# A change to a kernel

A Trainium2 kernel in raw Bass. Each change is traced through the code before it is run; then its result is given, and at the end why.

## The inputs

From the reference program:

~~~python
kernel_name = 'mk_decoder_preln_d1_seqx_r2_9cd521'
~~~

The reference program's inputs, by name, type and shape:

~~~text
x: float32 [2, 2048, 512]
ctx_1024: float32 [2, 77, 512]
mask_BxS2_ik0: int32 [2, 77]
L0_attn_Wq: float32 [1024, 512]
L0_attn_Wk: float32 [1024, 512]
L0_attn_Wv: float32 [1024, 512]
L0_attn_Wo: float32 [512, 1024]
L0_attn_rel_bias: float32 [32, 16]
L0_xattn_Wq: float32 [512, 512]
L0_xattn_bq: float32 [512]
L0_xattn_Wk: float32 [512, 512]
L0_xattn_bk: float32 [512]
L0_xattn_Wv: float32 [512, 512]
L0_xattn_bv: float32 [512]
L0_xattn_Wo: float32 [512, 512]
L0_xattn_bo: float32 [512]
L0_ffn_routing_token: float32 [512]
L0_ffn_gamma_light: float32 [512]
L0_ffn_w1_light: float32 [512, 256]
L0_ffn_b1_light: float32 [256]
L0_ffn_w2_light: float32 [256, 512]
L0_ffn_b2_light: float32 [512]
L0_ffn_gamma_heavy: float32 [512]
L0_ffn_w1_heavy: float32 [512, 2048]
L0_ffn_b1_heavy: float32 [2048]
L0_ffn_w2_heavy: float32 [2048, 512]
L0_ffn_b2_heavy: float32 [512]
~~~

## The kernel

This version passes the check below. Parts that the changes do not touch are left out, as marked.

~~~python
import math
from contextlib import ExitStack
import concourse.bass as bass
from concourse import mybir
F32 = mybir.dt.float32
F32R = mybir.dt.float32r
I32 = mybir.dt.int32
U32 = mybir.dt.uint32
ALU = mybir.AluOpType
ACT = mybir.ActivationFunctionType
AX = mybir.AxisListType
P = 128
NB, S, D = 2, 2048, 512
H, DK = 16, 64
INNER = H * DK
KT = D // P
NT = S // P
# ... lines 18 to 28 left out
PT_RING = 4
BLOCKS = S // 512
LOOKBACK = 2 * P
# ... lines 32 to 42 left out
    a, b, _ = near
# ... lines 44 to 56 left out
PART = QW // P
# ... lines 58 to 75 left out
CD, CL, CH, CK = 512, 77, 16, 32
CM = CD // P
HPT = P // CK
# ... lines 79 to 83 left out
        homes = {n: inner.enter_context(nc.sbuf_tensor(n, dims, F32R))
                 for n, dims in (("xn_hi", [P, KT, S]), ("xn_lo", [P, KT, S]), ("stacks", [P, 2, 4, S]))}
    for name, dims, dt in (("wo", [P, INNER // P, D], F32), ("wk2", [P, KT, CD], F32), ("wv2", [P, KT, CD], F32),
                           ("wo_hi", [P, INNER // P, D], F32R), ("wo_lo", [P, INNER // P, D], F32R),
                           ("k2", [P, NB, CM, HPT * CL], F32), ("v2", [CL, NB, CD], F32), ("ctx", [P, 2, INNER // P, P], F32),
                           ("x", [P, 4, D], F32), ("bq", [P, CM], F32), ("bo", [P, D], F32), ("spare", [P, 92], F32),
                           ("ctx_hi", [P, 2, INNER // P, P], F32R), ("ctx_lo", [P, 2, INNER // P, P], F32R),
                           ("t3_hi", [P, 2, KT, P], F32R), ("t3_lo", [P, 2, KT, P], F32R), ("wo2_hi", [P, KT, CD], F32R)):
        homes[name] = c.enter_context(nc.sbuf_tensor("both_" + name, dims, dt))
# ... lines 93 to 102 left out
def attention(nc, io, scr, homes):
    with ExitStack() as c:
        def sb(name, shape, dt=F32):
            return c.enter_context(nc.sbuf_tensor(name, shape, dt))
        def sem(name):
            return nc.alloc_semaphore(name)
# ... lines 109 to 129 left out
        ident = sb("ident", [P, P])
# ... lines 131 to 133 left out
        part = sb("part", [P, PART])
# ... lines 135 to 138 left out
        x_in, xn = [v_head[:, i, :, :].rearrange("p t e -> p (t e)").rearrange("p (a d) -> p a d", d=D) for i in range(2)]
# ... lines 140 to 145 left out
        ps = c.enter_context(nc.psum_tensor("ps", [P, 8, 512], F32))
        SC, PV, PB, MX = 0, 4, 5, 6
        wo, wo_hi, wo_lo, wq2, wk2, wv2, enc, bv, bk, k2, v2, ctx, x, bq = [
# ... lines 149 to 151 left out
        def max_bank(n, qt, pair):
            early = isinstance(n, int) and n < 0
# ... lines 154 to 187 left out
        def parts(n):
            inside = not isinstance(n, int)
            carry = inside or n > 0
            own = inside or n >= 0
# ... lines 192 to 194 left out
        def has_max(n, g):
            _, own, nxt, _ = parts(n)
            return own if g <= LAST_MAX else nxt
        @block.gpsimd
        def _(pool):
# ... lines 200 to 219 left out
            def head(n, k, side):
                carry, own, nxt, prep = parts(n)
# ... lines 222 to 247 left out
        def _(sp):
# ... lines 249 to 286 left out
            def fill(m, side):
# ... lines 288 to 296 left out
                for tb in range(BLOCKS):
                    cols = slice(tb * 512, (tb + 1) * 512)
                    own = slice(LOOKBACK + tb * 512, LOOKBACK + (tb + 1) * 512)
# ... lines 300 to 329 left out
            def head(n, side, h_next=None, h_weights=None, reload=False):
                carry, own, nxt, prep = parts(n)
                early = isinstance(n, int) and n == -1
# ... lines 333 to 407 left out
        def _(pe):
# ... lines 409 to 469 left out
            def score(side, st, half, kind):
# ... lines 471 to 532 left out
            def head(n, k, side):
                carry, own, nxt, prep = parts(n)
# ... lines 535 to 590 left out
        def _(act):
# ... lines 592 to 636 left out
            def exp(n, k, side, st):
# ... lines 638 to 642 left out
                sc = ps[:, SC + 2 * (st % 2):SC + 2 * (st % 2) + 2, :].rearrange("p a n -> p (a n)")
                if st in NEAR_STEPS:
                    act.wait_ge(s["biased"], n * N_NEAR + NEAR_STEPS.index(st) + 1)
                for a, z, which in segments(st):
                    if which == "near":
                        ins = act.activation(probs[:, st % PT_RING, a:z], near_s[:, st % 2, 0:z - a], ACT.Exp)
                    else:
                        bias = {"before": far_bias[:, side, 1:2], "after": far_bias[:, side, 0:1]}[which]
                        ins = act.activation(probs[:, st % PT_RING, a:z], sc[:, a:z], ACT.Exp, bias=bias)
# ... lines 652 to 672 left out
            def head(n, k, side):
                carry, own, nxt, prep = parts(n)
# ... lines 675 to 710 left out
            for piece in range(2):
                at = slice(piece * KT, (piece + 1) * KT)
                act.copy(wo_hi[:, at, :], wo[:, at, :]).then_inc(s["wo_hi"], 1)
        @block.vector
        def _(dve):
# ... lines 716 to 756 left out
            def largest(n, side, g, pair):
                late, qt = max_tile(g)
                m = n + 1 if late else n
                at = NT * 2 * m + 2 * qt + pair
# ... lines 761 to 768 left out
            def near(n, k, side, st):
# ... lines 770 to 775 left out
                sc = ps[:, SC + 2 * (st % 2):SC + 2 * (st % 2) + 2, :].rearrange("p a n -> p (a n)")[:, a:z]
# ... lines 777 to 795 left out
            def keys_out(b):
# ... lines 797 to 799 left out
                for hh in range(HPT):
                    r = slice(CK * hh, CK * hh + CK)
                    ins = dve.tensor_tensor(k2[r, b, :, hh * CL:(hh + 1) * CL], ps[r, MX, 0:CM * CL].rearrange("p (m c) -> p m c", c=CL),
# ... lines 803 to 807 left out
            def wo_low(piece):
                at = slice(piece * KT, (piece + 1) * KT)
                dve.wait_ge(s["wo_hi"], piece + 1)
                dve.tensor_tensor(wo_lo[:, at, :], wo[:, at, :], wo_hi[:, at, :].bitcast(F32), ALU.subtract).then_inc(s["wo_lo"], 1)
# ... lines 812 to 826 left out
            def head(n, k, side):
                carry, own, nxt, prep = parts(n)
# ... lines 829 to 875 left out
    return all_of(s)
def all_of(s):
    return [x for v in s.values() for x in (v if isinstance(v, tuple) else (v,))]
TB = 4
NTILES = NB * NT
NBLK = NTILES // TB
LIGHT = 256
# ... lines 883 to 889 stand in the diff
        def sem(name):
            return nc.alloc_semaphore("m_" + name)
        wo, wo_hi, wo_lo, wq2, k2, v2, ctx, x, bq, bo, ctx_hi, ctx_lo, t3_hi, t3_lo, wo2_hi = [
# ... lines 893 to 900 stand in the diff
        r3 = sb("r3", [P, 2, D])
# ... lines 902 to 907 stand in the diff
        stats = sb("stats", [P, 2, 6])
        mom = sb("mom", [P, 2, 2])
        rs, shift = sb("rs", [P, 2]), sb("shift", [P, 2])
        sq = sb("sq", [P, 2])
        junk, junk_v = sb("junk", [P, D]), sb("junk_v", [P, D])
        sdot = sb("sdot", [P, TB])
# ... lines 914 to 927 stand in the diff
        scr_r3 = scr["r3"].rearrange("(j p) d -> j p d", p=P)
        scr_xb = scr["xb"].rearrange("(j p) d -> j p d", p=P)
        scr_t3 = scr["t3"].rearrange("a p k (j n) -> a j p k n", n=P)
        LOADS_2 = [(wo2, "wo2")]
        ROWS_2 = [(bo, "bo"), (b2, "b2l"), (route, "route")]
# ... lines 933 to 935 left out
        def iterations(engine, iteration):
# ... lines 937 to 941 left out
            for j in range(NTILES - TB, NTILES + AGES - 1):
                iteration(j, j % TB, lambda age, j=j: j - age < NTILES, j + 1 < NTILES)
# ... lines 944 to 947 left out
        @block.sync
        def _(sp):
# ... lines 950 to 962 stand in the diff
                if here(3):
                    sp.wait_ge(s["r3"], j - 2)
                    sp.dma_start(scr_r3[j - 3], r3[:, other, :]).then_inc(s["r3_stored"][other], 16)
                    if a == 2:
                        sp.dma_start(scr["s"][(j - 6) // TB], sdot[:]).then_inc(s["s_stored"], 16)
                    sp.wait_ge(s["xb2"], j - 2)
                if more and (not isinstance(j, int) or j > 0):
                    sp.dma_start(x[:, (a + 1) % 4, :], rows_in[j + 1]).then_inc(s["x_in"][other], 16)
                if here(3):
                    sp.wait_ge(s["t3_lo"], j - 2)
                    sp.dma_start(scr_t3[0, j - 3], t3_hi[:, other, :, :].bitcast(F32)).then_inc(s["t3_stored"][other], 16)
                    sp.dma_start(scr_t3[1, j - 3], t3_lo[:, other, :, :].bitcast(F32)).then_inc(s["t3_stored"][other], 16)
                if here(2):
# ... lines 976 to 986 stand in the diff
            pool.memset(ident[:], 0.0).then_inc(s["zero"], 1)
            pool.wait_ge(s["zero"], 1)
            pool.affine_select(out=ident[:], in_=ident[:], compare_op=ALU.not_equal, fill=1.0, base=0,
                               pattern=[[-1, P]], channel_multiplier=1).then_inc(s["const"], 1)
            def keys_kept(b):
                for m in range(CM):
                    keys = k2[:, b, m, :].rearrange("p (h c) -> p h c", c=CL)
                    ins = pool.tensor_tensor(keys, keys, keep[:, b, :].unsqueeze(1).to_broadcast([P, HPT, CL]), ALU.mult)
# ... lines 995 to 1036 left out
        def _(pe):
# ... lines 1038 to 1051 left out
            def energies(j, a, pair):
# ... lines 1053 to 1059 left out
                for m in (2 * pair, 2 * pair + 1):
                    at, end = m * HPT * CL, (m + 1) * HPT * CL
                    cuts = [at] + [n for n in (512, 1024) if at < n < end] + [end]
                    for lo, hi in zip(cuts, cuts[1:]):
# ... lines 1064 to 1070 stand in the diff
                        pe.wait_ge(s["x1"], j)
                    terms = [(k, part, w) for k in range(INNER // P) for part, w in ((ctx_hi, wo_hi), (ctx_hi, wo_lo), (ctx_lo, wo_hi))]
                    for at, (k, part, w) in enumerate(terms):
                        mm = pe.matmul(ps[:, WO, :], part[:, a % 2, k, :], w[:, k, :], start=at == 0, stop=at == len(terms) - 1)
                    mm.then_inc(s["wo"], 1)
                for pair in range(CM // 2):
# ... lines 1077 to 1123 left out
        def _(act):
# ... lines 1125 to 1135 left out
            def iteration(j, a, here, more):
# ... lines 1137 to 1171 left out
                if here(1):
                    act.wait_ge(s["e2"], j)
                    et = e[:, 1 - a % 2, :, :]
                    act.activation(et, et, ACT.Exp, scale=CK ** -0.5).then_inc(s["ex"], 1)
                if here(0):
                    act.wait_ge(s["q2mm"], j + 1)
                    if known(j):
# ... lines 1179 to 1184 stand in the diff
            iterations(act, iteration)
# ... lines 1186 to 1194 stand in the diff
                st, mo, ep = (("st1", "mo1", "ep1"), ("st2", "mo2", "ep2"))[side]
                dve.bn_stats(stats[:, side, :], x[:, ring, :]).then_inc(s[st], 1)
                dve.wait_ge(s[st], count)
# ... lines 1198 to 1203 left out
            def iteration(j, a, here, more):
# ... lines 1205 to 1219 left out
                    dve.tensor_tensor(x[:, a, :], ps[:, WO, :], x[:, a, :], ALU.add).then_inc(s["x1"], 1)
# ... lines 1221 to 1226 left out
                    dve.tensor_scalar(r3[:, out, :], xn3[:, out, :], sq[:, 1:2], float(D) ** 0.5, ALU.mult, ALU.mult).then_inc(s["r3"], 1)
# ... lines 1228 to 1247 left out
                if here(2):
# ... lines 1249 to 1251 left out
                    dve.tensor_tensor(x[:, ring, :], ps[:, WO2, :], xb[:, ring, :], ALU.add).then_inc(s["x2"], 1)
                    dve.wait_ge(s["x2"], j - 1)
                    moments(ring, 1, j - 1)
                if here(1):
                    dve.wait_ge(s["ex"], j)
                    dve.tensor_reduce(sm[:], et, AX.X, ALU.add).then_inc(s["sm"], 1)
                    dve.wait_ge(s["sm"], j)
# ... lines 1259 to 1266 stand in the diff
N_ITERS, K_ROUTE, ROUTE_EPS = 50, 8.0, 0.1
LOWEST_EXP = -87.33654
LEVEL_BITS, LEVELS = 6, 5
# ... lines 1270 to 1284 stand in the diff
LIGHT_IN_STEP = LIGHT_IN_LEVEL * (LEVELS + 1)
LIGHT_AT_PLACE = {t: LIGHT_IN_STEP + 3 + i for i, t in enumerate(range(2, NT, 3))}
LIGHT_LAST = list(range(LIGHT_IN_STEP + 3 + len(LIGHT_AT_PLACE), NTILES))
# ... lines 1288 to 1311 stand in the diff
        w1_hi = sb("w1_hi", [P, KT, HEAVY], F32R)
        u = homes_of([("hidden", [P, LM, NB * S], F32)], [("w2_hi", [P, HM, D], F32R)])
        hidden, w2_hi = u["hidden"], u["w2_hi"]
        u = homes_of([("t3", [P, 2, 2, KT, TOKENS], F32R)], [("w2", [P, HM, D], F32)], [("w2_lo", [P, HM, D], F32R)])
        t3, w2, w2_lo = u["t3"], u["w2"], u["w2_lo"]
        u = homes_of([("rows", [P, S], F32), ("hits", [P, S], F32)],
                     [("turned_hi", [P, KT, NUM_HEAVY], F32R), ("turned_lo", [P, KT, NUM_HEAVY], F32R)])
        rows, hits, turned_hi, turned_lo = (u[n] for n in ("rows", "hits", "turned_hi", "turned_lo"))
# ... lines 1320 to 1330 stand in the diff
        tokens = sb("tokens", [P, 2, NT])
# ... lines 1332 to 1338 stand in the diff
        low = sb("low", [P, NB, NT])
        dif, ex = sb("dif", [P, NB, NT]), sb("ex", [P, NB, NT])
        neg_a = sb("neg_a", [P, NB])
        score, weight = sb("score", [P, NB, NT]), sb("weight", [P, NB, NT])
        kept = sb("kept", [P, NB, NT])
        base, level, found = (sb(n, [P, 1], I32) for n in ("base", "level", "found"))
        count, enough = sb("count", [P, 1]), sb("enough", [P, 1])
        own = sb("own", [P, P])
# ... lines 1347 to 1349 left out
        need = sb("need", [P, NB])
        gain = sb("gain", [P, NB, NT])
        what = sb("what", [P, NB, NT, 4], F32R)
# ... lines 1353 to 1376 stand in the diff
        out_tiles = out_rows.rearrange("(j p) d -> j p d", p=P)
        scr_xb = scr["xb"].rearrange("(j p) d -> j p d", p=P)
        scr_s = scr["s"].rearrange("(b q) p t -> b p q t", b=NB)
        def spread(ap):
            return ap.unsqueeze(2).to_broadcast([P, NB, NT])
        def released(engine, i):
            b, m = divmod(i, HM)
            if m == HM - 1:
                engine.wait_ge(s["ymm"], HT * (b + 1))
            else:
# ... lines 1387 to 1414 stand in the diff
                sp.dma_start(dst[:], io[name]).then_inc(s["weights"], 16)
            for j in range(4):
                xb_in(j)
            for dst, name in ROWS:
                sp.dma_start(dst[:], io[name].partition_broadcast(P)).then_inc(s["weights"], 16)
            sp.dma_start(w1[:], io["w1h"]).then_inc(s["w1_in"], 16)
            for j in range(NTILES):
# ... lines 1422 to 1426 left out
        def _(pool):
            pool.memset(ones[:], 1.0)
            pool.memset(zeros[:], 0.0)
            pool.memset(ident[:], 0.0).then_inc(s["zero"], 1)
            pool.wait_ge(s["zero"], 1)
            pool.affine_select(out=ident[:], in_=ident[:], compare_op=ALU.not_equal, fill=1.0, base=0,
                               pattern=[[-1, P]], channel_multiplier=1).then_inc(s["const"], 1)
# ... lines 1434 to 1440 stand in the diff
                for t in range(HT):
                    pool.indirect_dma_start(y[:, b, t, :], None, out_rows, bass.IndirectOffsetOnAxis(index[b][t][:, 0:1], 0)).then_inc(s["y_in"][b], 16)
            for b in range(NB):
                for t in range(HT):
                    pool.wait_ge(s["y"], HT * b + t + 1)
                    pool.indirect_dma_start(out_rows, bass.IndirectOffsetOnAxis(index[b][t][:, 0:1], 0), y[:, b, t, :], None).then_inc(s["scattered"], 16)
            pool.wait_ge(s["scattered"], 16 * NB * HT)
        @block.tensor
        def _(pe):
            pe.wait_ge(s["const"], 1)
            pe.wait_ge(s["top_own"], 1)
            pe.transpose(ps[0:1, 0, 0:P], top[:], ident[:]).then_inc(s["top_turned"], 1)
# ... lines 1453 to 1464 stand in the diff
                mm = pe.matmul(ps[:, 1 + q % 3, :], (wl1_hi, wl1_lo)[w][:, k, m * P:(m + 1) * P], t3[:, ch % 2, part, k, :],
                               start=at == 0, stop=at == len(HIDDEN_TERMS) - 1)
                if at == len(HIDDEN_TERMS) - 1:
                    mm.then_inc(s["hidden_mm"], 1)
# ... lines 1469 to 1479 stand in the diff
                pe.matmul(ps[:, 0, 0:1], own[:], sums[:], start=True, stop=True).then_inc(s["mm"], 1)
                for ch, m, at in hidden_of(i):
                    hidden_mm(ch, m, at)
            pe.wait_ge(s["neg_a"], 1)
            pe.matmul(ps[:, 0, 0:NB], ones[:], neg_a[:], start=True, stop=True).then_inc(s["neg_mm"], 1)
            for ch, m, at in hidden_of(N_ITERS):
                hidden_mm(ch, m, at)
# ... lines 1487 to 1531 left out
            def turn_rows(b, t):
                i = HT * b + t
                if t == 0:
                    pe.wait_ge(s["gathered"][b], 16 * HT)
                    if b:
                        pe.wait_ge(s["g"], HM * b)
                if t >= 2:
# ... lines 1539 to 1545 stand in the diff
                for t in hots_of(i):
                    hot_mm(1, t)
                if i >= TURN_FROM:
# ... lines 1549 to 1590 left out
        def _(act):
            act.preload_act_table_set("natural_log_exp_and_others")
            for i in range(N_ITERS):
                act.wait_ge(s["dif"], i + 1)
                act.activation(powers[:], arg[:], ACT.Exp, accum_out=sums[:]).then_inc(s["ex"], 1)
# ... lines 1596 to 1612 stand in the diff
            for n in range(GAMMA_PIECES):
                for k in range(KT):
                    piece = slice(n * 512, (n + 1) * 512)
                    act.activation(w1_hi[:, k, piece], w1[:, k, piece], ACT.Identity, scale=gamma[:, k:k + 1]).then_inc(s["gam"], 1)
            act.wait_ge(s["hidden_mm"], N_HIDDEN_MM)
# ... lines 1618 to 1645 left out
        def _(dve):
# ... lines 1647 to 1655 left out
            dve.tensor_reduce(top[:], s_half[:], AX.XY, ALU.max).then_inc(s["top_own"], 1)
            dve.tensor_scalar(scaled[:], s_half[:].rearrange("p h t -> p (h t)"), 1.0 / ROUTE_EPS, None, ALU.mult).then_inc(s["scaled"], 1)
            dve.wait_ge(s["top_turned"], 1)
            dve.tensor_reduce(top_row[:], ps[0:1, 0, 0:P].rearrange("o (b p) -> o b p", b=NB), AX.X, ALU.max).then_inc(s["top_row"], 1)
            dve.wait_ge(s["top_row"], 1)
            dve.tensor_scalar(top_wide[:].rearrange("o (b p) -> o b p", b=NB), top_row[:].unsqueeze(2).to_broadcast([1, NB, HALF]),
                              1.0 / ROUTE_EPS, 0.0, ALU.mult, ALU.min).then_inc(s["top_wide"], 1)
            dve.wait_ge(s["top_mm"], 1)
            dve.tensor_copy(lift[:], ps[:, 1, 0:1]).then_inc(s["lift"], 1)
            dve.wait_ge(s["scaled"], 1)
            dve.wait_ge(s["lift"], 1)
# ... lines 1667 to 1673 stand in the diff
                if j >= 4:
                    dve.wait_ge(s["light_stored"][j % 4], 16 * (j // 4))
                dve.tensor_tensor(light[:, j % 4, :], ps[:, 1 + j % 3, :], xb[:, j % 4, :], ALU.add).then_inc(s["light"], 1)
            for i in range(N_ITERS):
                dve.wait_ge(s["ahead"], i + 1)
                if i:
                    dve.wait_ge(s["logs"], i)
                dve.tensor_scalar(arg[:], ahead[:], log[:], 0.0, ALU.subtract, ALU.min).then_inc(s["dif"], 1)
                if i:
                    dve.tensor_tensor(lift[:], lift[:], log[:], ALU.add).then_inc(s["lift"], 1)
                    dve.wait_ge(s["lift"], i + 1)
# ... lines 1685 to 1695 stand in the diff
            dve.tensor_tensor(lift[:], lift[:], log[:], ALU.add).then_inc(s["lift"], 1)
            dve.wait_ge(s["lift"], N_ITERS + 1)
            for b in range(NB):
                first = slice(HALF * b, HALF * b + 1)
                ins = dve.tensor_scalar(neg_a[first, b:b + 1], lift[first, :], ROUTE_EPS, None, ALU.mult)
            ins.then_inc(s["neg_a"], 1)
            dve.wait_ge(s["s_max_in"], 32)
            dve.wait_ge(s["neg_mm"], 1)
            dve.tensor_tensor(low[:], s_max[:], spread(ps[:, 0, 0:NB]), ALU.subtract).then_inc(s["kept"], 1)
            dve.wait_ge(s["kept"], 1)
            dve.tensor_scalar(dif[:], low[:], 0.0, None, ALU.min).then_inc(s["arg"], 1)
            dve.wait_ge(s["arg"], 1)
            dve.tensor_scalar(kept[:], dif[:], LOWEST_EXP * ROUTE_EPS, None, ALU.is_ge).then_inc(s["kept"], 1)
            dve.wait_ge(s["kept"], 2)
            dve.wait_ge(s["sc1"], 1)
            dve.tensor_tensor(score[:], ex[:], kept[:], ALU.mult).then_inc(s["score"], 1)
# ... lines 1712 to 1735 left out
            for b in range(NB):
                first = slice(b * P // NB, b * P // NB + 1)
                ins = dve.tensor_copy(edge_own[first, b:b + 1], base[first, :].bitcast(F32))
# ... lines 1739 to 1761 left out
            for b in range(NB):
                ins = dve.tensor_tensor_scan(run[:, b, :], ps[:, 5, b * NT:(b + 1) * NT], zeros[:, b, :], 0.0, ALU.add, ALU.add)
# ... lines 1764 to 1779 left out
            for b in range(NB):
                ins = dve.tensor_tensor_scan(run[:, b, :], ps[:, 4, b * NT:(b + 1) * NT], zeros[:, b, :], 1.0, ALU.add, ALU.add)
# ... lines 1782 to 1796 left out
                dve.tensor_scalar(hot[:, i % 2, :], places[:], run[:, b, t:t + 1], None, ALU.is_equal).then_inc(s["hot"], 1)
# ... lines 1798 to 1800 left out
            def index_of(b):
# ... lines 1802 to 1804 left out
                dve.tensor_tensor(picked[:, b, :, :], parts4[:, b, :, 0:2], parts4[:, b, :, 2:4], ALU.add).then_inc(s["picked"], 1)
                dve.wait_ge(s["picked"], b + 1)
                for t in range(HT):
                    ins = dve.tensor_copy(index[b][t][:], picked[:, b, t, 0:1])
# ... lines 1809 to 1817 left out
                dve.tensor_tensor(w2_lo[:, m, :], w2[:, m, :], w2_hi[:, m, :].bitcast(F32), ALU.subtract).then_inc(s["w2_lo"], 1)
            def turned_low(b, t):
                dve.wait_ge(s["trt"], HT * b + t + 1)
                part = slice(t * P, (t + 1) * P)
                dve.tensor_tensor(turned_lo[:, :, part], ps[:, TURN + t % 2, :].rearrange("p (k n) -> p k n", k=KT),
                                  turned_hi[:, :, part].bitcast(F32), ALU.subtract).then_inc(s["trl"], 1)
            def values_low(i):
                dve.wait_ge(s["g_hi"], i + 1)
                if i >= G_RING:
                    released(dve, i - G_RING)
# ... lines 1828 to 1838 stand in the diff
                    light_out(LIGHT_AT_PLACE[t - 1])
            pairs_out(0)
            index_of(0)
# ... lines 1842 to 1869 left out
def clear(nc, sems):
    nc.clear_and_free_semaphores(sems)
    nc.all_engine_barrier()
def program(nc, io, out):
    scr = {}
    index = [[nc.alloc_sbuf_tensor(f"index{b}{t}", [P, 1], I32) for t in range(HT)] for b in range(NB)]
# ... lines 1876 to 1878 left out
    scr["rconst"] = nc.dram_tensor("scr_rconst", (H, 4), F32, kind="Internal").ap()
    scr["near"] = nc.dram_tensor("scr_near", (H, P, NEAR), F32, kind="Internal").ap()
    scr["v"] = nc.dram_tensor("scr_v", (NB, H, P, NT, DK), F32, kind="Internal").ap()
    scr["xn"] = nc.dram_tensor("scr_xn", (2, P, KT, S), F32, kind="Internal").ap()
    scr["ctx"] = nc.dram_tensor("scr_ctx", (NB, H, DK, S), F32, kind="Internal").ap()
    scr["inv"] = nc.dram_tensor("scr_inv", (QBLK, QW), F32, kind="Internal").ap()
    scr["neg"] = nc.dram_tensor("scr_neg", (QBLK, QW), F32, kind="Internal").ap()
    scr["t3"] = nc.dram_tensor("scr_t3", (2, P, KT, NB * S), F32, kind="Internal").ap()
    scr["xb"] = nc.dram_tensor("scr_xb", (NB * S, D), F32, kind="Internal").ap()
    scr["r3"] = nc.dram_tensor("scr_r3", (NB * S, D), F32, kind="Internal").ap()
    scr["s"] = nc.dram_tensor("scr_s", (NBLK, P, TB), F32, kind="Internal").ap()
# ... lines 1890 to 1897 stand in the diff
    from concourse import mybir as mb
    from concourse.bass_utils import run_bass_kernel_spmd
    nc = bacc.Bacc("TRN2", target_bir_lowering=False, num_devices=1)
# ... lines 1901 to 1910 left out
        "wo": tiles(a["L0_attn_Wo"].T),
        "wq2": tiles(a["L0_xattn_Wq"].T), "wk2": tiles(a["L0_xattn_Wk"].T),
        "wv2": tiles(a["L0_xattn_Wv"].T), "wo2": tiles(a["L0_xattn_Wo"].T),
# ... lines 1914 to 1919 left out
        "w1l": tiles(a["L0_ffn_w1_light"]), "b1l": columns(a["L0_ffn_b1_light"]),
# ... lines 1921 to 1930 left out
    io, feeds = {}, {}
    for name, arr in arrays.items():
        arr = np.ascontiguousarray(arr)
        feeds["in_" + name] = arr
        io[name] = nc.dram_tensor("in_" + name, arr.shape, mb.dt.from_np(arr.dtype), kind="ExternalInput").ap()
# ... lines 1936 to 1946 left out
    half = BUCKETS // 2
# ... lines 1948 to 1953 left out
~~~

## The check

Each version is built for the chip and then run in the instruction-level simulator with its race detector on. The run must end, and the outputs must be finite and agree with the reference within bounds. A version can fail by a data race, a semaphore race, a deadlock, NaN or inf, wrong values, a read of memory that it has not written, or a refusal by the build. The simulator fills memory that was never written with NaN and refuses most reads of bytes that still belong to an earlier tile.

## Change 1, to the kernel above

~~~diff
--- before.py
+++ after.py
@@ -883,7 +883,7 @@
 LM = LIGHT // P
 MASKED = -1e20
 AGES = 4
-def middle(nc, io, scr, homes):
+def middle(nc, io, scr, homes, early):
     with ExitStack() as c:
         def sb(name, shape, dt=F32):
             return c.enter_context(nc.sbuf_tensor("m_" + name, shape, dt))
@@ -893,8 +893,7 @@
             homes[n] for n in "wo wo_hi wo_lo wq2 k2 v2 ctx x bq bo ctx_hi ctx_lo t3_hi t3_lo wo2_hi".split()]
         wo2 = sb("wo2", [P, KT, CD])
         b2, route = (sb(n, [P, D]) for n in ("b2", "route"))
-        mask_i = sb("mask_i", [P, NB, CL], I32)
-        keep, drop = sb("keep", [P, NB, CL]), sb("drop", [P, NB, CL])
+        drop = sb("drop", [P, NB, CL])
         v2_now = sb("v2_now", [CL, CD])
         xb = wo[:, 0:4, :]
         xn1, xn3 = sb("xn1", [P, D]), sb("xn3", [P, 2, D])
@@ -902,6 +901,7 @@
         turned1 = sb("turned1", [P, KT, P])
         q2 = sb("q2", [P, CM, P])
         e = sb("e", [P, 2, CH, CL])
+        keep, mask_i = e[:, 0, 0:NB, :], e[:, 0, NB:2 * NB, :].bitcast(I32)
         pt = sb("pt", [CL, CH, P])
         o2_hi, o2_lo = (sb(n, [P, CM, P], F32R) for n in ("o2_hi", "o2_lo"))
         wo2_lo = sb("wo2_lo", [P, KT, CD], F32R)
@@ -914,14 +914,21 @@
         mx, sm = sb("mx", [P, CH]), sb("sm", [P, CH])
         expo = sb("expo", [P, 1])
         ident = sb("ident", [P, P])
+        _, s_half, hidden_0, right = handed(nc, c, "m_")
+        wl1_hi, wl1_lo = (right(n, [P, KT, LIGHT], F32R) for n in ("wl1_hi", "wl1_lo"))
+        gamma_l = sb("gamma_l", [P, KT])
+        wl1 = homes["wv2"][:, 0:2, :].rearrange("p a (k n) -> p (a k) n", n=LIGHT)
+        tokens = [homes[n][:, :, :].rearrange("p (a k) n -> p a k (n)", a=2) for n in ("wo_hi", "wo_lo")]
         ps = c.enter_context(nc.psum_tensor("m_ps", [P, 8, 512], F32))
         scores_ps = ps[:, 0:3, :].rearrange("p a n -> p (a n)")[:, 0:CH * CL]
         TP, WO, PV, TURN, WO2, Q2, ROWS = 3, 5, 6, 7, 4, 7, 3
         s = {n: sem(n) for n in """const mask_in weights_2 k2_kept v2_now wo x1 xb1 st1 mo1 ep1 pw1 xn1 tr1
             turned1 q2mm q2 emm e1 mx e2 ex sm rc p tp pt o2mm o2_hi o2_lo w2mm x2 xb2 sh1 sh2 wo2_hi wo2_lo st2 mo2 ep2 pw2 xn3 ss sq1 sq2 dot r3 rt t3_hi t3_lo
             ctx_hi ctx_lo mask1 zero held held_pool s_stored""".split()}
-        for n in ("ctx_in", "x_in", "xb_stored", "r3_stored", "t3_stored"):
+        for n in ("ctx_in", "x_in"):
             s[n] = (sem(n + "0"), sem(n + "1"))
+        own = dict(s)
+        s.update(early)
         block = c.enter_context(nc.Block())
         rows_in = io["x"].rearrange("b (t p) d -> (b t) p d", p=P)
         scr_ctx = scr["ctx"].rearrange("b h e s -> b (h e) s").rearrange("b (k p) (t s) -> b t p k s", p=P, s=P)
@@ -950,13 +957,23 @@
             for t in range(2):
                 sp.sem_inc(s["ctx_in"][t], 16)
                 sp.sem_inc(s["x_in"][t], 16)
-            sp.dma_start(mask_i[:], io["mask"].partition_broadcast(P)).then_inc(s["mask_in"], 16)
+            sp.dma_start(mask_i, io["mask"].partition_broadcast(P)).then_inc(s["mask_in"], 16)
             for dst, name in LOADS_2:
                 sp.dma_start(dst[:], io[name]).then_inc(s["weights_2"], 16)
             for dst, name in ROWS_2:
                 sp.dma_start(dst[:], io[name].partition_broadcast(P)).then_inc(s["weights_2"], 16)
+            for dst, name in ((wl1, "w1l"), (gamma_l[:], "gamma_l")):
+                sp.dma_start(dst, io[name]).then_inc(s["wl1_in"], 16)
             def iteration(j, a, here, more):
                 side, other = a % 2, 1 - a % 2
+                if isinstance(j, int) and j == NTILES:
+                    sp.wait_ge(s["wo"], NTILES)
+                    for ch in range(N_EARLY):
+                        for w in range(2):
+                            sp.wait_ge(s["t3_stored"][w], 64 * (ch + 1))
+                        for part in range(2):
+                            sp.dma_start(tokens[ch][:, part, :, :].bitcast(F32),
+                                         scr["t3"][part][:, :, ch * TOKENS:(ch + 1) * TOKENS]).then_inc(s["t3_early"][ch], 16)
                 if here(0) and (not isinstance(j, int) or j + 2 < NTILES):
                     sp.wait_ge(s["ctx_lo"], j + 1)
                     sp.dma_start(ctx[:, side, :, :], scr_ctx[(j + 2) // NT, (j + 2) % NT]).then_inc(s["ctx_in"][side], 16)
@@ -976,11 +993,12 @@
                     sp.wait_ge(s["xb2"], j - 1)
                     sp.dma_start(scr_xb[j - 2], xb[:, (a + 2) % 4, :]).then_inc(s["xb_stored"][side], 16)
             iterations(sp, iteration)
-            for side in range(2):
-                sp.wait_ge(s["r3_stored"][side], 16 * NTILES // 2)
-                sp.wait_ge(s["xb_stored"][side], 16 * NTILES // 2)
-                sp.wait_ge(s["t3_stored"][side], 32 * NTILES // 2)
             sp.wait_ge(s["s_stored"], 16 * NBLK)
+            scr_s = scr["s"].rearrange("(b q) p t -> b p q t", b=NB)
+            for b in range(NB):
+                for half in range(2):
+                    sp.dma_start(s_half[HALF * b:HALF * b + HALF, half, :].rearrange("p (q t) -> p q t", t=TB),
+                                 scr_s[b, HALF * half:HALF * half + HALF]).then_inc(s["s_in"], 16)
         @block.gpsimd
         def _(pool):
             pool.memset(expo[:], -0.5)
@@ -1064,7 +1082,28 @@
                         mm = pe.matmul(scores_ps[:, lo:hi], q2[:, m, :], k2[:, batch, m, lo - at:hi - at], start=True, stop=True)
                 if pair == CM // 2 - 1:
                     mm.then_inc(s["emm"], 1)
+            def light_early(first_at, end_at):
+                for n in range(first_at, end_at):
+                    q, at = divmod(n, len(HIDDEN_TERMS))
+                    ch, m = divmod(q, LM)
+                    if at == 0:
+                        if q == 0:
+                            pe.wait_ge(s["wl1_lo"], 1)
+                            pe.wait_ge(s["x1"], NTILES)
+                        if q == 1:
+                            pe.wait_ge(s["q2"], NTILES * CM)
+                        if m == 0:
+                            pe.wait_ge(s["t3_early"][ch], 32)
+                        if q >= 2:
+                            pe.wait_ge(s["hid"], q - 1)
+                    k, part, w = HIDDEN_TERMS[at]
+                    mm = pe.matmul(ps[:, (WO, Q2)[q % 2], :], (wl1_hi, wl1_lo)[w][:, k, m * P:(m + 1) * P], tokens[ch][:, part, k, :],
+                                   start=at == 0, stop=at == len(HIDDEN_TERMS) - 1)
+                    if at == len(HIDDEN_TERMS) - 1:
+                        mm.then_inc(s["hid_mm"], 1)
             def iteration(j, a, here, more):
+                if isinstance(j, int) and j in EARLY_AT:
+                    light_early(*EARLY_AT[j])
                 if here(0):
                     pe.wait_ge(s["ctx_lo"], j + 1)
                     if known(j):
@@ -1179,6 +1218,11 @@
                         act.wait_ge(s["emm"], j)
                     for m in range(CM):
                         act.activation(q2[:, m, :], ps[:, Q2, m * P:(m + 1) * P], ACT.Identity, bias=bq[:, m:m + 1]).then_inc(s["q2"], 1)
+                if isinstance(j, int) and j == NTILES - 2:
+                    act.wait_ge(s["wl1_in"], 32)
+                    for k in range(KT):
+                        ins = act.activation(wl1_hi[:, k, :], wl1[:, k, :], ACT.Identity, scale=gamma_l[:, k:k + 1])
+                    ins.then_inc(s["wl1_hi"], 1)
             context_hi(0, 0)
             act.wait_ge(s["weights_2"], N_2)
             act.copy(wo2_hi[:], wo2[:]).then_inc(s["wo2_hi"], 1)
@@ -1186,9 +1230,9 @@
         @block.vector
         def _(dve):
             dve.wait_ge(s["mask_in"], 16)
-            dve.tensor_scalar(keep[:], mask_i[:], 0.0, None, ALU.not_equal).then_inc(s["mask1"], 1)
+            dve.tensor_scalar(keep, mask_i, 0.0, None, ALU.not_equal).then_inc(s["mask1"], 1)
             dve.wait_ge(s["mask1"], 1)
-            dve.tensor_scalar(drop[:], keep[:], -MASKED, MASKED, ALU.mult, ALU.add).then_inc(s["mask1"], 1)
+            dve.tensor_scalar(drop[:], keep, -MASKED, MASKED, ALU.mult, ALU.add).then_inc(s["mask1"], 1)
             dve.wait_ge(s["wo2_hi"], 1)
             dve.tensor_tensor(wo2_lo[:], wo2[:], wo2_hi[:].bitcast(F32), ALU.subtract).then_inc(s["wo2_lo"], 1)
             def moments(ring, side, count):
@@ -1259,8 +1303,17 @@
                     dve.reciprocal(sm[:], sm[:]).then_inc(s["rc"], 1)
                     dve.wait_ge(s["rc"], j)
                     dve.tensor_tensor(et, et, sm[:].unsqueeze(2).to_broadcast([P, CH, CL]), ALU.mult).then_inc(s["p"], 1)
+                if isinstance(j, int) and j == NTILES - 2:
+                    dve.wait_ge(s["wl1_hi"], 1)
+                    for k in range(KT):
+                        ins = dve.scalar_tensor_tensor(wl1_lo[:, k, :], wl1[:, k, :], gamma_l[:, k:k + 1], wl1_hi[:, k, :].bitcast(F32), ALU.mult, ALU.subtract)
+                    ins.then_inc(s["wl1_lo"], 1)
+                if isinstance(j, int) and j in EARLY_OUT:
+                    for q in EARLY_OUT[j]:
+                        dve.wait_ge(s["hid_mm"], q + 1)
+                        dve.tensor_copy(hidden_0[:, q % LM, q // LM * TOKENS:(q // LM + 1) * TOKENS], ps[:, (WO, Q2)[q % 2], :]).then_inc(s["hid"], 1)
             iterations(dve, iteration)
-    return all_of(s)
+    return all_of(own)
 HEAVY, NUM_HEAVY = 2048, 512
 HM = HEAVY // P
 HT = NUM_HEAVY // P
@@ -1270,15 +1323,17 @@
 TOKENS = 512
 NCHUNK = NB * S // TOKENS
 HIDDEN_TERMS = [(k, part, w) for k in range(KT) for part, w in ((0, 0), (0, 1), (1, 0))]
-HIDDEN = [(ch, m, at) for ch in range(NCHUNK) for m in range(LM) for at in range(len(HIDDEN_TERMS))]
-HIDDEN_FROM, HIDDEN_STEP = 6, 4
-SPLIT_AT = 3
+N_EARLY = 2
+EARLY_AT = {NTILES: (0, 12), NTILES + 1: (12, 30), NTILES + 2: (30, 48)}
+EARLY_OUT = {NTILES: (0,), NTILES + 1: (1,), NTILES + 2: (2, 3)}
+HIDDEN = [(ch, m, at) for ch in range(N_EARLY, NCHUNK) for m in range(LM) for at in range(len(HIDDEN_TERMS))]
+HIDDEN_FROM, HIDDEN_STEP = 2, 3
 def hidden_of(i):
     first = (i - HIDDEN_FROM) * HIDDEN_STEP
     return HIDDEN[max(first, 0):max(first + HIDDEN_STEP, 0) if i < N_ITERS else len(HIDDEN)]
 def hidden_done(i):
     last = len(HIDDEN_TERMS) - 1
-    return [ch * LM + m for ch, m, at in hidden_of(i) if at == last]
+    return [(ch - N_EARLY) * LM + m for ch, m, at in hidden_of(i) if at == last]
 LIGHT_IN_LEVEL = 2
 def light_of_level(lv):
     return list(range(LIGHT_IN_LEVEL * (lv + 1), LIGHT_IN_LEVEL * (lv + 2)))
@@ -1288,24 +1343,24 @@
 GAMMA_PIECES = HEAVY // 512
 G_RING = 3
 TURN_FROM = len(LIGHT_LAST) - HT
-N_HIDDEN_MM = NCHUNK * LM
 def hots_of(i):
     single = 2 * len(LIGHT_LAST) - NT
     return [i] if i < single else [2 * i - single, 2 * i - single + 1]
+N_HIDDEN_MM = (NCHUNK - N_EARLY) * LM
 HALF = P // NB
-def routed(nc, io, scr, out, index):
+def routed(nc, io, scr, out, index, early):
     with ExitStack() as c:
         def sb(name, shape, dt=F32):
             return c.enter_context(nc.sbuf_tensor("r_" + name, shape, dt))
         def sem(name):
             return nc.alloc_semaphore("r_" + name)
-        def homes_of(*uses):
+        def homes_of(*uses, side=None):
             named = {}
             for i, use in enumerate(uses):
                 with ExitStack() as inner:
                     at = c if i == len(uses) - 1 else inner
                     for name, dims, dt in use:
-                        named[name] = at.enter_context(nc.sbuf_tensor("r_" + name, dims, dt))
+                        named[name] = at.enter_context(nc.sbuf_tensor("r_" + name, dims, dt, side=side))
             return named
         u = homes_of([("w1", [P, KT, HEAVY], F32)], [("w1_lo", [P, KT, HEAVY], F32R)])
         w1, w1_lo = u["w1"], u["w1_lo"]
@@ -1320,11 +1375,11 @@
         u = homes_of([("xb", [P, 4, D], F32), ("light", [P, 4, D], F32)],
                      [("g", [P, 2, NUM_HEAVY], F32), ("g_hi", [P, G_RING, NUM_HEAVY], F32R), ("g_lo", [P, G_RING, NUM_HEAVY], F32R)])
         xb, light, g, g_hi, g_lo = u["xb"], u["light"], u["g"], u["g_hi"], u["g_lo"]
-        u = homes_of([("wl1", [P, KT, LIGHT], F32), ("wl1_hi", [P, KT, LIGHT], F32R), ("wl1_lo", [P, KT, LIGHT], F32R),
-                      ("wl2", [P, LM, D], F32)],
-                     [("of_y_0", [P, HT, D], F32), ("hot", [P, 2, NUM_HEAVY], F32R)], [("y", [P, NB, HT, D], F32)])
-        hot = u["hot"]
-        wl1, wl1_hi, wl1_lo, wl2, y = u["wl1"], u["wl1_hi"], u["wl1_lo"], u["wl2"], u["y"]
+        rows_1, s_half, hidden_0, right = handed(nc, c, "r_")
+        r3 = (sb("rows_0", [P, HT, D]), rows_1)
+        u = homes_of([("wl1_hi", [P, KT, LIGHT], F32R), ("wl1_lo", [P, KT, LIGHT], F32R), ("wl2", [P, LM, D], F32)],
+                     [("hot", [P, 2, NUM_HEAVY], F32R)], [("y", [P, NB, HT, D], F32)], side="right")
+        hot, wl1_hi, wl1_lo, wl2, y = (u[n] for n in ("hot", "wl1_hi", "wl1_lo", "wl2", "y"))
         gamma, b1 = sb("gamma", [P, KT]), sb("b1", [P, HM])
         b2 = sb("b2", [P, D])
         places = sb("places", [P, NUM_HEAVY])
@@ -1332,7 +1387,6 @@
         steps = sb("steps", [P, LEVELS], I32)
         above = sb("above", [P, P])
         s_max = sb("s_max", [P, NB, NT])
-        s_half = sb("s_half", [P, 2, NT])
         scaled, ahead, arg, powers = (sb(n, [P, 2 * NT]) for n in ("scaled", "ahead", "arg", "powers"))
         sums, log, lift = (sb(n, [P, 1]) for n in ("sums", "log", "lift"))
         top, top_row, top_wide = sb("top", [P, 1]), sb("top_row", [1, NB]), sb("top_wide", [1, P])
@@ -1353,24 +1407,22 @@
         pairs = sb("pairs", [4, NB, NUM_HEAVY])
         parts4 = sb("parts4", [P, NB, HT, 4])
         picked = sb("picked", [P, NB, HT, 2])
-        r3 = sb("r3", [P, NB, HT, D])
-        gamma_l, bl1 = sb("gamma_l", [P, KT]), sb("bl1", [P, LM])
+        bl1 = sb("bl1", [P, LM])
         ident, ones = sb("ident", [P, P]), sb("ones", [P, P])
         ps = c.enter_context(nc.psum_tensor("r_ps", [P, 8, 512], F32))
         HOT, TURN, FIRST, PAIRS = 7, 4, 4, (4, 7)
-        s = {n: sem(n) for n in """weights w1_in const zero s_in s_max_in top_own top_turned top_row top_wide top_mm lift scaled ahead gam dif ex mm logs neg_a neg_mm arg kept sc1 sc score w
+        s = {n: sem(n) for n in """weights w1_in const zero s_max_in top_own top_turned top_row top_wide top_mm lift scaled ahead gam dif ex mm logs neg_a neg_mm arg kept sc1 sc score w
             bc bcr t1 cnt en en_mm f1 f2 base over mm1 r1 r2 r3s sel mm2 p1 p2 place hot hot_mm pairs pairs_tr parts4 gain edge_own edge_mm edge picked index
-            tr trt trl w1_lo w2_hi w2_lo gmm g g_hi g_lo used ymm y1 y scattered light_in wl1_in wl1_hi wl1_lo hidden_mm hidden gelu_l light_mm light""".split()}
+            tr trt trl w1_lo w2_hi w2_lo gmm g g_hi g_lo used ymm y1 y scattered light_in hidden_mm hidden gelu_l light_mm light""".split()}
         for n in ("gathered", "y_in", "t3_in"):
             s[n] = (sem(n + "_0"), sem(n + "_1"))
+        s.update(early)
         for n in ("xb_in", "light_stored", "w2_in"):
             s[n] = tuple(sem(f"{n}_{q}") for q in range(4))
         block = c.enter_context(nc.Block())
         LOADS = [(gamma, "gamma_h"), (b1, "b1h"), (tokens, "tokens"), (steps, "steps"), (above, "above")]
         ROWS = [(b2, "b2h"), (places, "places")]
         N_LOADS = 16 * (len(LOADS) + len(ROWS))
-        LOADS_HIDDEN = [(wl1[:], "w1l"), (gamma_l[:], "gamma_l")]
-        N_HIDDEN = 16 * len(LOADS_HIDDEN)
         LOADS_LIGHT = [(wl2[:], "w2l"), (bl1[:], "b1l")]
         N_LIGHT = 16 * len(LOADS_LIGHT)
         out_rows = out.rearrange("b s d -> (b s) d")
@@ -1387,28 +1439,24 @@
                 engine.wait_ge(s["used"], (HM - 1) * b + m + 1)
         @block.sync
         def _(sp):
-            def s_in(b, half):
-                sp.dma_start(s_half[HALF * b:HALF * b + HALF, half, :].rearrange("p (q t) -> p q t", t=TB),
-                             scr_s[b, HALF * half:HALF * half + HALF]).then_inc(s["s_in"], 16)
             def tokens_in(ch):
                 for part in range(2):
                     sp.dma_start(t3[:, ch % 2, part, :, :].bitcast(F32),
                                  scr["t3"][part][:, :, ch * TOKENS:(ch + 1) * TOKENS]).then_inc(s["t3_in"][ch % 2], 16)
             def xb_in(j):
                 sp.dma_start(xb[:, j % 4, :], scr_xb[j]).then_inc(s["xb_in"][j % 4], 16)
-            for b in range(NB):
-                for half in range(2):
-                    s_in(b, half)
-            for dst, name in LOADS_HIDDEN:
-                sp.dma_start(dst, io[name]).then_inc(s["wl1_in"], 16)
-            for ch in range(2):
+            for side in range(2):
+                sp.wait_ge(s["t3_stored"][side], 32 * NTILES // 2)
+                sp.wait_ge(s["xb_stored"][side], 16 * NTILES // 2)
+                sp.wait_ge(s["r3_stored"][side], 16 * NTILES // 2)
+            for ch in range(N_EARLY, N_EARLY + 2):
                 tokens_in(ch)
             for dst, name in LOADS_LIGHT:
                 sp.dma_start(dst, io[name]).then_inc(s["light_in"], 16)
-            for ch in range(2, NCHUNK):
-                sp.wait_ge(s["hidden_mm"], LM * (ch - 1))
+            for ch in range(N_EARLY + 2, NCHUNK):
+                sp.wait_ge(s["hidden_mm"], LM * (ch - N_EARLY - 1))
                 tokens_in(ch)
-                if ch == 3:
+                if ch == N_EARLY + 3:
                     for b in range(NB):
                         sp.dma_start(s_max[:, b, :].rearrange("p (q t) -> p q t", t=TB), scr_s[b]).then_inc(s["s_max_in"], 16)
             for dst, name in LOADS:
@@ -1434,7 +1482,7 @@
             for b in range(NB):
                 pool.wait_ge(s["index"], b + 1)
                 for t in range(HT):
-                    pool.indirect_dma_start(r3[:, b, t, :], None, scr["r3"], bass.IndirectOffsetOnAxis(index[b][t][:, 0:1], 0)).then_inc(s["gathered"][b], 16)
+                    pool.indirect_dma_start(r3[b][:, t, :], None, scr["r3"], bass.IndirectOffsetOnAxis(index[b][t][:, 0:1], 0)).then_inc(s["gathered"][b], 16)
                 if b == 0:
                     for q in range(4):
                         pool.wait_ge(s["light_stored"][q], 16 * NTILES // 4)
@@ -1453,12 +1501,10 @@
             pe.wait_ge(s["top_wide"], 1)
             pe.matmul(ps[:, 1, 0:1], top_wide[:], ones[0:1, 0:1], start=True, stop=True).then_inc(s["top_mm"], 1)
             def hidden_mm(ch, m, at):
-                q = ch * LM + m
+                q = (ch - N_EARLY) * LM + m
                 if at == 0:
                     if m == 0:
-                        pe.wait_ge(s["t3_in"][ch % 2], 32 * (ch // 2 + 1))
-                    if q == 0:
-                        pe.wait_ge(s["wl1_lo"], 1)
+                        pe.wait_ge(s["t3_in"][ch % 2], 32 * ((ch - N_EARLY) // 2 + 1))
                     if q >= 3:
                         pe.wait_ge(s["hidden"], q - 2)
                 k, part, w = HIDDEN_TERMS[at]
@@ -1469,11 +1515,11 @@
             def light_mm(j):
                 pe.wait_ge(s["gelu_l"], LM * (j // 4 + 1))
                 if j == 0:
-                    pe.wait_ge(s["hidden"], NCHUNK * LM)
+                    pe.wait_ge(s["hidden"], N_HIDDEN_MM)
                 if j >= 3:
                     pe.wait_ge(s["light"], j - 2)
                 for k in range(LM):
-                    mm = pe.matmul(ps[:, 1 + j % 3, :], hidden[:, k, j * P:(j + 1) * P], wl2[:, k, :], start=k == 0, stop=k == LM - 1)
+                    mm = pe.matmul(ps[:, 1 + j % 3, :], (hidden_0 if j // 4 < N_EARLY else hidden)[:, k, j * P:(j + 1) * P], wl2[:, k, :], start=k == 0, stop=k == LM - 1)
                 mm.then_inc(s["light_mm"], 1)
             for i in range(N_ITERS):
                 pe.wait_ge(s["ex"], i + 1)
@@ -1539,7 +1585,7 @@
                     pe.wait_ge(s["trt"], i - 1)
                     pe.wait_ge(s["trl"], i - 1)
                 for k in range(KT):
-                    mm = pe.transpose(ps[:, TURN + t % 2, k * P:(k + 1) * P], r3[:, b, t, k * P:(k + 1) * P], ident[:])
+                    mm = pe.transpose(ps[:, TURN + t % 2, k * P:(k + 1) * P], r3[b][:, t, k * P:(k + 1) * P], ident[:])
                 mm.then_inc(s["tr"], 1)
             for i, j in enumerate(LIGHT_LAST):
                 light_mm(j)
@@ -1596,17 +1642,16 @@
                 act.wait_ge(s["mm"], i + 1)
                 act.wait_ge(s["lift"], i + 1)
                 act.activation(log[:], ps[:, 0, 0:1], ACT.Ln, scale=1.0 / K_ROUTE).then_inc(s["logs"], 1)
-                if i == SPLIT_AT:
-                    act.wait_ge(s["wl1_in"], N_HIDDEN)
-                    for k in range(KT):
-                        ins = act.activation(wl1_hi[:, k, :], wl1[:, k, :], ACT.Identity, scale=gamma_l[:, k:k + 1])
-                    ins.then_inc(s["wl1_hi"], 1)
             act.wait_ge(s["arg"], 1)
             act.activation(ex[:], dif[:], ACT.Exp, scale=1.0 / ROUTE_EPS).then_inc(s["sc1"], 1)
             act.wait_ge(s["light_in"], N_LIGHT)
             for q in range(NCHUNK * LM):
-                part = hidden[:, q % LM, q // LM * TOKENS:(q // LM + 1) * TOKENS]
-                act.wait_ge(s["hidden"], q + 1)
+                ch = q // LM
+                part = (hidden_0 if ch < N_EARLY else hidden)[:, q % LM, ch * TOKENS:(ch + 1) * TOKENS]
+                if ch < N_EARLY:
+                    act.wait_ge(s["hid"], q + 1)
+                else:
+                    act.wait_ge(s["hidden"], q - N_EARLY * LM + 1)
                 act.activation(part, part, ACT.Gelu, bias=bl1[:, q % LM:q % LM + 1]).then_inc(s["gelu_l"], 1)
             act.wait_ge(s["weights"], N_LOADS)
             act.wait_ge(s["w1_in"], 16)
@@ -1667,7 +1712,8 @@
             dve.tensor_scalar(ahead[:], scaled[:], lift[:], None, ALU.subtract).then_inc(s["ahead"], 1)
             def hidden_out(q):
                 dve.wait_ge(s["hidden_mm"], q + 1)
-                dve.tensor_copy(hidden[:, q % LM, q // LM * TOKENS:(q // LM + 1) * TOKENS], ps[:, 1 + q % 3, :]).then_inc(s["hidden"], 1)
+                ch = q // LM + N_EARLY
+                dve.tensor_copy(hidden[:, q % LM, ch * TOKENS:(ch + 1) * TOKENS], ps[:, 1 + q % 3, :]).then_inc(s["hidden"], 1)
             def light_out(j):
                 dve.wait_ge(s["light_mm"], j + 1)
                 dve.wait_ge(s["xb_in"][j % 4], 16 * (j // 4 + 1))
@@ -1685,11 +1731,6 @@
                     dve.tensor_scalar(ahead[:], scaled[:], lift[:], None, ALU.subtract).then_inc(s["ahead"], 1)
                 else:
                     dve.sem_inc(s["ahead"], 1)
-                if i == SPLIT_AT + 1:
-                    dve.wait_ge(s["wl1_hi"], 1)
-                    for k in range(KT):
-                        ins = dve.scalar_tensor_tensor(wl1_lo[:, k, :], wl1[:, k, :], gamma_l[:, k:k + 1], wl1_hi[:, k, :].bitcast(F32), ALU.mult, ALU.subtract)
-                    ins.then_inc(s["wl1_lo"], 1)
                 for q in hidden_done(i - 1):
                     hidden_out(q)
             dve.wait_ge(s["logs"], N_ITERS)
@@ -1828,11 +1869,11 @@
                 dve.tensor_tensor(g_lo[:, i % G_RING, :], g[:, i % 2, :], g_hi[:, i % G_RING, :].bitcast(F32), ALU.subtract).then_inc(s["g_lo"], 1)
             def biased(b, t):
                 dve.wait_ge(s["ymm"], HT * b + t + 1)
-                dve.tensor_tensor(r3[:, b, t, :], ps[:, t, :], b2[:], ALU.add).then_inc(s["y1"], 1)
+                dve.tensor_tensor(r3[b][:, t, :], ps[:, t, :], b2[:], ALU.add).then_inc(s["y1"], 1)
             def weighed(b, t):
                 dve.wait_ge(s["y_in"][b], 16 * HT)
                 dve.wait_ge(s["y1"], HT * b + t + 1)
-                dve.scalar_tensor_tensor(y[:, b, t, :], r3[:, b, t, :], picked[:, b, t, 1:2], y[:, b, t, :], ALU.mult, ALU.add).then_inc(s["y"], 1)
+                dve.scalar_tensor_tensor(y[:, b, t, :], r3[b][:, t, :], picked[:, b, t, 1:2], y[:, b, t, :], ALU.mult, ALU.add).then_inc(s["y"], 1)
             for t in range(NT):
                 hot_of(0, t)
                 if t - 1 in LIGHT_AT_PLACE:
@@ -1890,8 +1931,18 @@
     with ExitStack() as c:
         homes = shared(nc, c)
         clear(nc, attention(nc, io, scr, homes))
-        clear(nc, middle(nc, io, scr, homes))
-    routed(nc, io, scr, out, index)
+        early = {n: nc.alloc_semaphore("r_" + n) for n in ("s_in", "wl1_in", "wl1_hi", "wl1_lo", "hid_mm", "hid")}
+        for n in ("t3_early", "xb_stored", "r3_stored", "t3_stored"):
+            early[n] = (nc.alloc_semaphore(f"r_{n}_0"), nc.alloc_semaphore(f"r_{n}_1"))
+        clear(nc, middle(nc, io, scr, homes, early))
+    routed(nc, io, scr, out, index, early)
+def handed(nc, c, stage):
+    def right(name, dims, dt=F32):
+        return c.enter_context(nc.sbuf_tensor(stage + name, dims, dt, side="right"))
+    rows_1 = right("rows_1", [P, HT, D])
+    s_half = right("s_half", [P, 2, NT])
+    hidden_0 = rows_1[:, :, :].rearrange("p (m a) d -> p m (a d)", m=LM)
+    return rows_1, s_half, hidden_0, right
 def kernel(**inputs):
     import numpy as np
     import concourse.bacc as bacc
~~~

### Trace

1. The diff, in order.
- `middle` gains `early`. `keep` and `mask_i` become views of `e[:, 0]`.
- `handed` allocates `rows_1`/`hidden_0` and `s_half` on the right. `right` adds `wl1_hi` and `wl1_lo`. `wl1` lies in `wv2`, `tokens` in `wo_hi` and `wo_lo`.
- The `*_stored` semaphores and `s_in`, `wl1_in`, `wl1_hi`, `wl1_lo`, `hid_mm`, `hid`, `t3_early` outlive `middle`.
- SP loads `wl1`, two token chunks and `s_half`. The final stored waits move to `routed`.
- PE gets `light_early` on banks 5 and 7. ACT and DVE split `wl1` at j=30. DVE copies banks into `hidden_0`.
- `routed` runs only chunks 2..7, with `HIDDEN_FROM, HIDDEN_STEP = 2, 3`. `r3` becomes `rows_0`/`rows_1`, and `hot`, `wl2`, `y` move right.

2. Does `middle` fit? The printed homes are 65536 (wo, wk2, wv2, wo_hi, wo_lo) + 9856 + 4096 + 8192 + 8192 + 16 + 2048 + 368 + 16384 + 8192 + 8192 = 131072 bytes, the same as `xn_hi`, `xn_lo` and `stacks`. The indices add 32.
The middle's left part: wo2 8192, b2/route 4096, drop 616, v2_now 2048, xn1 2048, xn3 4096, r3 4096, turned1 2048, q2 2048, e 9856, pt 8192, o2 4096, wo2_lo 8192, small statistics 88, junks 4096, sdot 16, mx/sm 128, expo 4, ident 512, gamma_l 16. That is 64484. The right part is 8192 + 128 + 8192 = 16512.
The total is 212100, against about 212,800 usable (about 208 KiB as the Trainium skill's SBUF page gives it), so about 700 bytes are spare before padding. The home of `wq2` is in lines left out. If it were separate, the sum would not fit; the printed lines do not show it. Moving 1232 bytes of mask into `e` would be just what brings a sum of 213332 under the limit, which fits a `wq2` that is an alias.

3. Does `routed` still fit? `y` 16384 and the two row halves 16384 replace `y` 16384 and `r3` 16384. `s_half` only moves and `gamma_l` goes. No growth.

4. Do the right-hand names in both stages meet at one address? Both call `handed` before any other right allocation: rows_1, s_half, then wl1_hi, wl1_lo in the same order and size. The bytes written in `middle` are those read in `routed`. The engine barrier in `clear` separates compute writes from the later reads.

5. Does the view of `e[:, 0]` lose `keep` too soon? Tile 0's energies are written to `e[:, 0]` in iteration 1. DVE reads `keep` for `drop` earlier in its own stream, with a `mask1` wait. Pool's `keys_kept(0)` feeds PE through `k2_kept`, then `emm`, then DVE. For `keys_kept(1)` the call and the PE wait are in lines left out. If PE waits for both batches it closes; the printed text shows no contrary value. This remains open.

6. Are the tokens safe in `wo_hi`/`wo_lo`? SP at j=32 waits `wo` >= 32, so the last WO matmul is finished. Chunk 0 is tiles 0..3, two per side, two DMAs of 16 each: 64 on each side; chunk 1 needs 128. Both match `64 * (ch + 1)`. Could a later store meet the count? Each side's buffer is rewritten only after its store, and these tiles are long past at j=32. Two DMAs give `t3_early[ch]` 32, the value PE waits for.

7. PE banks. q=0 uses bank 5 after `x1` = 32, so DVE has read the last WO. q=1 uses bank 7 after `q2` = 32*4. TP and ROWS are 3, WO2 4, PV 6, scores 0..2, so later ages do not name bank 5 or 7 unless through TURN, whose printed partner is the Q2 projection of age 0. q=2 opens in bank 5 at n=24 and stays open from j=33 to j=34; no other matmul starts there between.

8. Order over engines. j=30: ACT waits `wl1_in` 32, writes hi; DVE then writes lo. j=32: PE does 0..11, DVE copies q0. j=33: PE does 12..29; q2 needs `hid` >= 1, given at DVE's j=32. j=34: q3 needs `hid` >= 2, given at j=33; DVE copies 2 and 3. The static range ends at 34, so all 48 terms run. No cycle.

9. DMAs that outlive `middle`. Stores still read `xb` (bytes from 0), `t3_hi`/`t3_lo` (about 114.7k to 122.9k) and `r3` (near 152k to 156k). Pool memsets `ones`, `zeros`, `ident` without waiting. The large left buffers of `routed` take 163840 bytes and `rows_0` another 8192, so those memsets lie above 172k. The regions under the stores are `w1`, `t3` and `xb`/`light`. SP fills them only after all `t3_stored`, `xb_stored`, `r3_stored` waits, and `light` is written after `xb_in`. The race question closes here.

10. DRAM: `s_half` loads follow `s_stored` = 128. The gather of `scr["r3"]` on Pool has no direct stored wait, but SP's waits precede `t3_in`, which leads through PE and DVE to `index`. Ordered.

11. The reduced hidden product: 6*2*12 = 144 terms; iterations 2..49 give 48*3 = 144. `t3_in` for chunks 2 and 3 is 32, for 4 and 5 is 64. The refill of chunk 4 waits `hidden_mm` >= 2, chunk 5 >= 4. q=11 ends at i=49, so DVE must take `hidden_done(49)` after its loop; that tail is left out. The old schedule finished no q at i=49, so whether the tail covers it is not shown.

12. Overlays at the right end T: `hot` is at T-4096..T, over `wl1_hi`, written after the hidden matmuls. `y[:, 0]` is T-16384..T-8192 and covers `wl2`; Pool waits for all `light_stored` before that gather. `y[:, 1]` covers `hot` and follows `index` for b=1. `rows_1` is gathered for b=1 after the same light waits, so the `hidden_0` reads are over.

13. The weighing: every printed wait matches its count. The riskiest new access is DVE's first write of `e[:, 0]` over `keep`, closed for batch 0 by `k2_kept` and `emm` and unseen for batch 1. Next come the tight space and the hidden tail. No printed line leads to a failure, so the forecast is that it passes.

Verdict before the run: it passes the check (chance of passing: 71 in 100).

### Result

The version read memory that it had not written, or went out of bounds.

~~~text
RuntimeError: Attempt to read data for sbuf tensor r_s_half (id: 112) accessed memory that's potentially conflicting with
  - m_s_half (line 1941, 
~~~

## Trying a fix

The message names `r_s_half` as the tensor read and `m_s_half` as the conflict; after `(line 1941, ` it is cut. Line 1941 is the `nc.sbuf_tensor` call in `right`. `middle` calls `handed(nc, c, "m_")`, and its SP loads fill `m_s_half`. `routed` calls `handed(nc, c, "r_")`, which makes a second tensor on the same bytes, and DVE reads it without a new write. Equal addresses, step 4's argument, do not hand over ownership. `hidden_0`, `wl1_hi` and `wl1_lo` have the same slip: written under `m_` names and read under `r_` names. A repair must use one tensor object for each across both stages, yet keep the bytes reserved in `routed` and let `hot` and `y` reuse them later. Keeping the first objects and leaving the second allocations as unused reservations does this without moving an address.

~~~diff
--- before.py
+++ after.py
@@ -884,5 +884,5 @@
 MASKED = -1e20
 AGES = 4
-def middle(nc, io, scr, homes, early):
+def middle(nc, io, scr, homes, early, handed_on):
     with ExitStack() as c:
         def sb(name, shape, dt=F32):
@@ -915,5 +915,5 @@
         expo = sb("expo", [P, 1])
         ident = sb("ident", [P, P])
-        _, s_half, hidden_0, right = handed(nc, c, "m_")
+        _, s_half, hidden_0, right = handed(nc, c, "m_", handed_on)
         wl1_hi, wl1_lo = (right(n, [P, KT, LIGHT], F32R) for n in ("wl1_hi", "wl1_lo"))
         gamma_l = sb("gamma_l", [P, KT])
@@ -1349,5 +1349,5 @@
 N_HIDDEN_MM = (NCHUNK - N_EARLY) * LM
 HALF = P // NB
-def routed(nc, io, scr, out, index, early):
+def routed(nc, io, scr, out, index, early, handed_on):
     with ExitStack() as c:
         def sb(name, shape, dt=F32):
@@ -1376,9 +1376,10 @@
                      [("g", [P, 2, NUM_HEAVY], F32), ("g_hi", [P, G_RING, NUM_HEAVY], F32R), ("g_lo", [P, G_RING, NUM_HEAVY], F32R)])
         xb, light, g, g_hi, g_lo = u["xb"], u["light"], u["g"], u["g_hi"], u["g_lo"]
-        rows_1, s_half, hidden_0, right = handed(nc, c, "r_")
+        rows_1, s_half, hidden_0, right = handed(nc, c, "r_", handed_on)
         r3 = (sb("rows_0", [P, HT, D]), rows_1)
         u = homes_of([("wl1_hi", [P, KT, LIGHT], F32R), ("wl1_lo", [P, KT, LIGHT], F32R), ("wl2", [P, LM, D], F32)],
                      [("hot", [P, 2, NUM_HEAVY], F32R)], [("y", [P, NB, HT, D], F32)], side="right")
-        hot, wl1_hi, wl1_lo, wl2, y = (u[n] for n in ("hot", "wl1_hi", "wl1_lo", "wl2", "y"))
+        hot, wl2, y = (u[n] for n in ("hot", "wl2", "y"))
+        wl1_hi, wl1_lo = (handed_on[n] for n in ("wl1_hi", "wl1_lo"))
         gamma, b1 = sb("gamma", [P, KT]), sb("b1", [P, HM])
         b2 = sb("b2", [P, D])
@@ -1935,9 +1936,11 @@
         for n in ("t3_early", "xb_stored", "r3_stored", "t3_stored"):
             early[n] = (nc.alloc_semaphore(f"r_{n}_0"), nc.alloc_semaphore(f"r_{n}_1"))
-        clear(nc, middle(nc, io, scr, homes, early))
-    routed(nc, io, scr, out, index, early)
-def handed(nc, c, stage):
+        handed_on = {}
+        clear(nc, middle(nc, io, scr, homes, early, handed_on))
+    routed(nc, io, scr, out, index, early, handed_on)
+def handed(nc, c, stage, handed_on):
     def right(name, dims, dt=F32):
-        return c.enter_context(nc.sbuf_tensor(stage + name, dims, dt, side="right"))
+        at = c.enter_context(nc.sbuf_tensor(stage + name, dims, dt, side="right"))
+        return handed_on.setdefault(name, at)
     rows_1 = right("rows_1", [P, HT, D])
     s_half = right("s_half", [P, 2, NT])
~~~

Every handed value is now read through the tensor that wrote it, and the unused `r_` allocations still reserve the same bytes, so the space total and the overlays stay unchanged. Using a tensor after its allocation has closed is what `homes_of` already does with `w1`. The main remaining risk is the left-out tail: q=11 ends at i=49 and needs its copy after the loop. The read check may also have hidden other faults. Chance of passing: 74 in 100.

The patched version passed the check.

The run confirms that reading through the writer's tensors satisfies the check; the patched version was not run on a chip. It proves no hunk alone, and the counts and the spare bytes stay as they were. The patch only quiets the check: instructions, addresses and waits are unchanged, and nothing is given up. "A repair must use one tensor object for each" is too strong: `routed` could also reload `s_half` under its own name.

## Why change 1 failed

The rule comes from the check's text, which refuses most reads of bytes that still belong to an earlier tile. Before the change `routed` filled its own tensors: `s_in(b, half)` loaded the scores, and ACT and DVE split the light weights there. The change moved those writes into `middle`. On a chip the failing version would probably read the same bytes, given its waits on the surviving semaphores; it was not run there.

The trace in hindsight. Step 4 stops too early, at "The bytes written in `middle` are those read in `routed`." The address arithmetic was sound, but it was assumed that equal addresses suffice for the check. Asking who writes under the name `r_s_half` before the first read finds nobody, since the diff deletes `s_in`. `homes` already showed the accepted form, one handle made by `shared` and used by two stages.

Step 13 repeats the miss by naming `e[:, 0]` as the riskiest new access and by saying that no printed line leads to a failure. Step 3 holds: `wl1` (4096 bytes) also goes from `routed`, but it lay in the range that `y` takes, so the total is the same. Step 12 does not define T: `handed` lies at the very right end first, so T must mean the end below `rows_1` and `s_half`, and with that reading its offsets hold. In step 1, "The `*_stored` semaphores" can mean only the three pairs in `early`: `s_stored` stays in `own` and is cleared with `middle`. The open points of steps 5 and 11 are no fault that the check finds: the patched version passed with those lines unchanged.

To carry over. When a change hands SBUF data from one stage to the next by allocating again at the same address, look for a write under the new tensor's name before its first read. If there is none, read through the tensor that wrote the bytes, or load them again under the new name. This checker goes by the owning tensor, so matching offsets do not suffice.
